# A change to a kernel

A Trainium2 kernel in Tile. Each change is traced through the code before it is run; then its result is given, and at the end why.

## The inputs

The reference program's inputs, by name, type and shape:

~~~text
x: float32 [4, 64, 128, 128]
L0_conv_in_proj_w: float32 [256, 64]
L0_conv_conv_w: float32 [128, 4]
L0_conv_conv_b: float32 [128]
L0_conv_x_proj_w: float32 [36, 128]
L0_conv_dt_proj_w: float32 [128, 4]
L0_conv_dt_proj_b: float32 [128]
L0_conv_A_log: float32 [128, 16]
L0_conv_D: float32 [128]
L0_conv_out_proj_w: float32 [64, 128]
L0_conv_proj_w: float32 [64, 64]
L0_conv_proj_b: float32 [64]
L0_conv_ln_g: float32 [64]
L0_conv_ln_b: float32 [64]
L1_conv_w1: float32 [8, 8, 8]
L1_conv_b1: float32 [8, 8]
L1_conv_w2: float32 [8, 8, 8]
L1_conv_b2: float32 [8, 8]
L2_conv_conv1_w: float32 [64, 64, 3, 3]
L2_conv_conv1_b: float32 [64]
L2_conv_bn1_g: float32 [64]
L2_conv_bn1_b: float32 [64]
L2_conv_bn1_m: float32 [64]
L2_conv_bn1_v: float32 [64]
L2_conv_conv2_w: float32 [64, 64, 3, 3]
L2_conv_conv2_b: float32 [64]
L2_conv_bn2_g: float32 [64]
L2_conv_bn2_b: float32 [64]
L2_conv_bn2_m: float32 [64]
L2_conv_bn2_v: float32 [64]
L2_conv_eca_w: float32 [1, 1, 3]
L3_conv_conv1_w: float32 [64, 64, 3, 3]
L3_conv_conv1_b: float32 [64]
L3_conv_conv2_w: float32 [64, 64, 3, 3]
L3_conv_conv2_b: float32 [64]
L3_conv_ln1_w: float32 [64]
L3_conv_ln1_b: float32 [64]
L3_conv_ln2_w: float32 [64]
L3_conv_ln2_b: float32 [64]
L3_conv_in_proj_w: float32 [256, 64]
L3_conv_conv1d_w: float32 [128, 1, 4]
L3_conv_conv1d_b: float32 [128]
L3_conv_x_proj_w: float32 [132, 128]
L3_conv_dt_proj_w: float32 [128, 4]
L3_conv_dt_proj_b: float32 [128]
L3_conv_A_log: float32 [128, 64]
L3_conv_D_param: float32 [128]
L3_conv_out_proj_w: float32 [64, 128]
L3_conv_fc1_w: float32 [256, 64]
L3_conv_fc1_b: float32 [256]
L3_conv_dw_w: float32 [256, 1, 3, 3]
L3_conv_dw_b: float32 [256]
L3_conv_fc2_w: float32 [64, 256]
L3_conv_fc2_b: float32 [64]
~~~

## The kernel

This version passes the check below. Parts that the changes do not touch are left out, as marked.

~~~python
import math
from contextlib import ExitStack
import numpy as np
import concourse.bass as bass
import concourse.tile as tile
from concourse import mybir
from concourse._compat import with_exitstack
F32 = mybir.dt.float32
AF = mybir.ActivationFunctionType
ALU = mybir.AluOpType
AX = mybir.AxisListType
PSUM = bass.MemoryType.PSUM
DRAM = bass.MemoryType.DRAM
P = 128
B, C, HH, WW = 4, 64, 128, 128
HW = HH * WW
TC = 1024
NH = TC // 512
DI = 128
# ... lines 20 to 25 stand in the diff
RTOL = 10.0 * 128 * 2.0 ** -23
LAMBD = 0.01
def _const_table():
    eye = np.eye(P)
    half = np.kron(np.eye(2), np.ones((C, C)))
    j2 = half / C
    c = np.arange(P)
    shift = [half * (c[:, None] - c[None, :] + 1 == k) for k in range(3)]
    p8, p16, p32 = np.arange(8), np.arange(16), np.arange(32)
    zak = np.kron(np.exp(-2j * np.pi * np.outer(p8, p8) / 8), np.eye(16))
    perm = np.kron(np.eye(8), np.eye(16)[(-p16) % 16])
    ang = 2 * np.pi * np.outer(p16, p16) / 16
    hart = np.kron(np.eye(8), np.cos(ang) + np.sin(ang))
    back = np.einsum(
        "pm,rn->prmn",
        np.exp(-2j * np.pi * np.outer(p8, p8) / 8) / np.sqrt(8.0),
        np.exp(-1j * ang),
    ).reshape(P, P) / (16.0 * np.sqrt(8.0))
    back = np.concatenate([back, back], axis=1)
    k32 = 2 * np.pi * np.outer(p32, p32) / 32
    cos, sin = np.tile(np.cos(k32), (4, 1)), np.tile(np.sin(k32), (4, 1))
    n, y = c[:, None] // SIZE, c[None, :] // SIZE
    dist = (SIZE * ((y - n) % NUM) + c[None, :] % SIZE - P / 2.0) ** 2
    side = np.arange(64, P + 1)[None, :]
    parts = {
        "eye": eye,
        "cent": eye - j2,
        "j2": j2,
        "neye": -eye,
        "sel": np.tile(np.eye(DD), (NQ, 1)),
# ... lines 56 to 72 left out
        "iarea": np.repeat(1.0 / (side * side), P, axis=0),
        "ones": np.ones((P, P)),
    }
    off, at = {}, 0
    for k, v in parts.items():
        off[k] = (at, at + v.shape[1])
# ... lines 79 to 84 stand in the diff
    def __init__(self, nc, pool, cst, upto=None):
        w = _OFF[upto][1] if upto else _CONST.shape[1]
        self.t = pool.tile([P, w], F32, name="cst")
        nc.sync.dma_start(self.t, cst[:, :w])
    def __getattr__(self, k):
        a, b = _OFF[k]
        return self.t[:, a:b]
def _dup(nc, pool, ap, name, eng=None):
    t = pool.tile([P, ap.shape[1]], F32, name=name)
    for h in range(2):
        (eng or nc.sync).dma_start(t[64 * h : 64 * (h + 1)], ap)
    return t
def _rstd(nc, out, in_, eps):
    nc.scalar.activation(out, in_, AF.Ln, bias=eps)
    nc.scalar.activation(out, out, AF.Exp, scale=-0.5)
class _Mamba:
    def __init__(self, ctx, tc, K, nst, w, units):
        nc = self.nc = tc.nc
        self.tc = tc
        self.K, self.nst, self.ng, self.units = K, nst, nst // NQ, units
        cp = self.cp = ctx.enter_context(tc.tile_pool(name="mc", bufs=1))
# ... lines 106 to 112 stand in the diff
            cw = cp.tile([P, DI], F32, name=f"cw{k}")
            for h in range(2):
                nc.sync.dma_start(
                    cw[64 * h : 64 * (h + 1)],
                    w["conv_wT"][2 * k + h : 2 * k + h + 1, :].to_broadcast([64, DI]),
                )
            nc.vector.tensor_mul(cw, wx, cw)
            self.taps.append(cw)
        self.wz = cp.tile([P, DI], F32, name="wz")
        nc.vector.memset(self.wz, 0.0)
        nc.sync.dma_start(self.wz[64:], w["in_wT"][:, DI:])
        self.wbc = cp.tile([P, 2 * nst], F32, name="wbc")
        nc.sync.dma_start(self.wbc, w["xp_bcT"])
        self.spread = {}
        for g in sorted({u[1] for u in units if u[0] == "D"}):
            s = self.spread[g] = cp.tile([P, P], F32, name=f"spread{g}")
            nc.vector.tensor_copy(
                s.rearrange("p (q e) -> p q e", q=NQ),
                self.wbc[:, NQ * g : NQ * (g + 1)].unsqueeze(2).to_broadcast([P, NQ, DD]),
            )
        xpd = cp.tile([4, DI], F32, name="xpd")
        nc.sync.dma_start(xpd, w["xp_dt"])
        dtw = cp.tile([4, DI], F32, name="dtw")
        nc.sync.dma_start(dtw, w["dt_wT"])
        pm = self.pm()
        nc.tensor.matmul(pm[:, :DI], xpd, dtw, start=True, stop=True)
        self.wdt = cp.tile([P, DI], F32, name="wdt")
        nc.vector.tensor_copy(self.wdt, pm[:, :DI])
        cols = {}
        for k in ("conv_b", "dt_b", "D"):
            cols[k] = cp.tile([P, 1], F32, name=f"col_{k}")
# ... lines 144 to 237 stand in the diff
            n = NQ * g + q
# ... lines 239 to 271 stand in the diff
            c["no"] = i
            mine = [{"c": c, "kind": u[0], "g": u[1], "js": u[2:] or tuple(range(ND))} for u in self.units]
            for k, u in enumerate(mine):
                later = {j for v in mine[k + 1 :] for j in v["js"]}
                u |= {"hc": {}, "first": k == 0, "stop": set(u["js"]) - later, "end": k + 1 == len(mine)}
                u["at"] = len(its)
                its += [(u, j) for j in u["js"]]
                u["last"] = len(its) - 1
            us += mine
# ... lines 281 to 287 stand in the diff
            if u["kind"] == "D":
                last_mul[u["c"]["no"], j] = u["at"]
        upto = [0.0]
        for u, _ in its:
# ... lines 292 to 300 stand in the diff
                    break
                row = ND * c["no"] + j
                if k == "dl":
                    free = row < 5 or nexp > last_exp[divmod(row - 5, ND)]
                else:
# ... lines 306 to 351 stand in the diff
                if not todo:
                    if nmul == len(groups) or groups[nmul]["c"]["no"] > ready:
                        break
                    if nmul > 1 and groups[nmul - 2]["last"] > i:
                        break
                    v = groups[nmul]
                    v["bxT"], todo, one = self._scaled(v["c"], v["g"])
                    nmul += 1
# ... lines 360 to 374 stand in the diff
                hs, das.pop(i), bxs.pop(i), 0.0 if u["c"].get("reset") else st, ALU.mult, ALU.add
            )
            nc.gpsimd.tensor_copy(st, hs[:, TC - 1 : TC])
# ... lines 378 to 420 stand in the diff
    units = [("D", 0, 0, 1), ("A", 2), ("D", 0, 2, 3), ("A", 3), ("D", 1, 0, 1), ("D", 1, 2, 3)]
    m = _Mamba(ctx, tc, K, 16, w, units)
    cp, wp = m.cp, m.wp
    eps = cp.tile([P, 1], F32, name="eps")
    nc.vector.memset(eps, 1e-5)
    pw = cp.tile([64, 64], F32, name="pw")
    nc.sync.dma_start(pw, w["proj_w"])
    ow = cp.tile([64, DI], F32, name="ow")
    nc.sync.dma_start(ow, w["out_w"])
    pb = cp.tile([64, 1], F32, name="pb")
    nc.sync.dma_start(pb, w["proj_b"])
    pm = m.pm()
    nc.tensor.matmul(pm[:64, :64], pw, K.cent[:64, :64], start=True, stop=True)
    m1 = cp.tile([64, 64], F32, name="m1")
    nc.vector.tensor_copy(m1, pm[:64, :64])
    pm = m.pm()
    nc.tensor.matmul(pm[:, :64], ow, m1, start=True, stop=True)
    woT = cp.tile([P, 64], F32, name="woT")
    nc.vector.tensor_copy(woT, pm[:, :64])
    cent2 = cp.tile([64, P], F32, name="cent2")
    for h in range(2):
        nc.vector.tensor_copy(cent2[:, 64 * h : 64 * (h + 1)], K.cent[:64, :64])
    pm = m.pm()
    nc.tensor.matmul(pm[:, :1], cent2, pb, start=True, stop=True)
    ob = cp.tile([P, 1], F32, name="ob")
    nc.vector.tensor_copy(ob, pm[:, :1])
# ... lines 447 to 456 stand in the diff
        for h, back in ((0, 3), (1, 2)):
            rows = S[64 * h : 64 * (h + 1)]
            lead = min(back, max(0, back - t0))
            if lead:
                if b:
                    nc.sync.dma_start(rows[:, :lead], x[b - 1, :, HW - lead :])
                else:
                    nc.gpsimd.memset(rows[:, :lead], 0.0)
            nc.sync.dma_start(rows[:, lead:], x[b, :, t0 - back + lead : t0 - back + TC + 2])
# ... lines 466 to 502 stand in the diff
    R = 32
    with tc.tile_pool(name="sob", bufs=2) as sp, tc.tile_pool(name="sobc", bufs=1) as sc, tc.tile_pool(
        name="sobp", bufs=1, space=PSUM
    ) as pp:
        best = sc.tile([P, B, HH // R], F32, name="best")
        for b in range(B):
            img = x1[b].rearrange("c (h r w) -> (c h) r w", h=2, w=C)
            for k in range(HH // R):
                r0 = k * R
                X = sp.tile([P, R + 2, C + 2], F32, name="X", tag="X")
                lo, hi = max(r0 - 1, 0), min(r0 + R + 1, HH)
                at = lo - (r0 - 1)
                nc.gpsimd.memset(X[:, :, 0:1], 0.0)
                nc.gpsimd.memset(X[:, :, C + 1 : C + 2], 0.0)
                if at:
                    nc.gpsimd.memset(X[:, 0:1, :], 0.0)
                if hi < r0 + R + 1:
                    nc.gpsimd.memset(X[:, R + 1 : R + 2, :], 0.0)
                nc.sync.dma_start(X[:, at : at + hi - lo, 1 : C + 1], img[:, lo:hi, :])
                up, mid, dn = X[:, 0:R, :], X[:, 1 : R + 1, :], X[:, 2 : R + 2, :]
                v = sp.tile([P, R, C + 2], F32, name="v", tag="v")
                nc.gpsimd.tensor_add(v, up, dn)
                nc.vector.scalar_tensor_tensor(v, mid, 2.0, v, ALU.mult, ALU.add)
# ... lines 526 to 531 left out
                nc.vector.scalar_tensor_tensor(gy, d[:, :, 1 : C + 1], 2.0, gy, ALU.mult, ALU.add)
# ... lines 533 to 545 left out
def _dual_window(tc, K, lm, nscale, r4):
    nc = tc.nc
    with ExitStack() as ctx:
        cp = ctx.enter_context(tc.tile_pool(name="dw", bufs=1))
        ip = ctx.enter_context(tc.tile_pool(name="dwi", bufs=2))
# ... lines 551 to 557 left out
        nc.scalar.activation(win, K.kcol, AF.Exp, scale=nscale)
# ... lines 559 to 575 left out
        nc.tensor.matmul(pr, K.perm, ph, start=True, stop=True)
# ... lines 577 to 604 left out
        tr = col("tr", 2)
# ... lines 606 to 610 left out
        nc.tensor.matmul(pt, K.ones, tr, start=True, stop=True)
# ... lines 612 to 621 left out
        X = ip.tile([P, 2, P], F32, name="X", tag="X")
# ... lines 623 to 625 left out
        for _ in range(NS_SIGN):
# ... lines 627 to 635 left out
            X = ip.tile([P, 2, P], F32, name="X", tag="X")
# ... lines 637 to 644 left out
        A = cp.tile([P, P], F32, name="A")
        nc.vector.scalar_tensor_tensor(A, pk[:, 0, :], 0.5, qi, ALU.mult, ALU.add)
        X = A
        for _ in range(NS_INV):
# ... lines 649 to 655 left out
            X = ip.tile([P, P], F32, name="Xi", tag="Xi")
# ... lines 657 to 661 left out
        nc.tensor.matmul(pu, X, c, start=True, stop=True)
# ... lines 663 to 676 left out
def layer1(ctx, tc, K, w, x1, x2):
# ... lines 678 to 682 left out
    nc.scalar.activation(lm, mg, AF.Ln, scale=20.0 / (HH * WW))
    nscale = cp.tile([P, 1], F32, name="nscale")
    nc.scalar.activation(nscale, lm, AF.Exp, scale=0.5)
# ... lines 686 to 704 left out
    nc.scalar.activation(hmf, K.dist, AF.Exp, scale=nscale)
# ... lines 706 to 725 left out
    xp = ctx.enter_context(tc.tile_pool(name="l1x", bufs=2))
    wp = ctx.enter_context(tc.tile_pool(name="l1w", bufs=1))
    pa = ctx.enter_context(tc.tile_pool(name="l1p", bufs=4, space=PSUM))
    MU = P // G
    for b in range(B):
        X = xp.tile([P, HH, C], F32, name="X1", tag="X1")
        nc.sync.dma_start(X, x1[b].rearrange("c (h r w) -> (c h) r w", h=2, w=C))
        for g in range(NG):
# ... lines 734 to 745 left out
            for k0 in range(0, G, 8):
                p = ps().rearrange("p (k n) -> p k n", k=8)
                for k in range(8):
                    rows = slice((k0 + k) * MU, (k0 + k + 1) * MU)
# ... lines 750 to 764 left out
            xs = wp.tile([P, G, P], F32, name="xs", tag="xs")
# ... lines 766 to 836 left out
def layer2_convs3(ctx, tc, K, w, w3, x2, x3, t3):
    nc = tc.nc
    cp = ctx.enter_context(tc.tile_pool(name="l2c", bufs=1))
    wp = ctx.enter_context(tc.tile_pool(name="l2w", bufs=3))
# ... lines 841 to 848 left out
    eps = cp.tile([P, 1], F32, name="eps2")
# ... lines 850 to 852 left out
        g, b, m, v, cb = (
            _dup(nc, cp, w[k], f"{k}_") for k in (f"bn{i}_g", f"bn{i}_b", f"bn{i}_m", f"bn{i}_v", f"c{i}_b")
        )
# ... lines 856 to 868 left out
    bufs = []
# ... lines 870 to 876 left out
    a, bb = bufs
    ain, bin_ = (t[:, 1 : HH + 1, 1 : WW + 1] for t in bufs)
    def into(dst, func, scale, bias):
        def done(i, r, h, p):
            at = slice(64 * h, 64 * (h + 1))
            nc.scalar.activation(
# ... lines 883 to 885 left out
                scale=scale if isinstance(scale, float) else scale[at],
                bias=bias[at],
            )
        return done
    NSUM = HH // 2 + 1
    for pr in range(B // 2):
# ... lines 892 to 906 left out
        sq = wp.tile([P, NSUM], F32, name="sq", tag="sq")
        nc.vector.tensor_tensor_scan(sq, K.ones[:, :NSUM], add, 0.0, ALU.mult, ALU.add)
        nc.vector.tensor_mul(sq, sq, K.iarea)
        py = sm.tile([P, NSUM], F32, name="py", tag="py")
        nc.tensor.matmul(py, band, sq, start=True, stop=True)
        sg = wp.tile([P, NSUM], F32, name="sg", tag="sg")
        nc.scalar.activation(sg, py, AF.Sigmoid)
        nc.vector.tensor_mul(sg, sg, sq)
        gate = wp.tile([P, 1], F32, name="gate", tag="gate")
        nc.vector.tensor_reduce(gate, sg, AX.X, ALU.add)
        nc.vector.tensor_scalar_mul(gate, gate, 1.0 / NSUM)
        for r in range(0, HH, 8):
            rows = slice(r, r + 8)
            res = wp.tile([P, 8, WW], F32, name="res2", tag="res2")
            nc.sync.dma_start(res, img2[:, rows, :])
            nc.vector.scalar_tensor_tensor(res, ain[:, rows, :], gate, res, ALU.mult, ALU.add)
            nc.scalar.activation(ain[:, rows, :], res, AF.Relu)
            nc.sync.dma_start(img3[:, rows, :], ain[:, rows, :])
        _conv(tc, cv, wts[2], a, into(bin_, AF.Relu, 1.0, bias3[0]))
        tok = t3[2 * pr : 2 * pr + 2].rearrange("b c (r w) -> (b c) r w", w=WW)
        stage = {}
        def store(i, r, h, p):
            at = slice(64 * h, 64 * (h + 1))
            if r % 16 == 0 and i == 0:
                stage["t"] = wp.tile([P, 16, WW], F32, name="tok", tag="tok", bufs=2)
# ... lines 932 to 935 left out
                nc.sync.dma_start(tok[:, r - 12 : r + 4, :], stage["t"])
        _conv(tc, cv, wts[3], bb, store)
@with_exitstack
def layer3_mamba(ctx, tc, K, w, t3, x3, s3, n3):
    nc = tc.nc
    units = []
    for k in range(10):
        units += [("D", k // 2, 2 * (k % 2), 2 * (k % 2) + 1), ("A", 5 + k)]
    m = _Mamba(ctx, tc, K, 64, w, units + [("A", 15)])
    cp = m.cp
    eps = cp.tile([P, 1], F32, name="eps3")
    nc.vector.memset(eps, 1e-5)
    woT = cp.tile([P, 64], F32, name="woT")
# ... lines 949 to 957 stand in the diff
        X = c["X"] = m.t("X", 1)
        if t0:
            nc.sync.dma_start(X[:64], t3[b, :, t0 - 1 : t0 - 1 + TC])
        else:
            nc.gpsimd.memset(X[:64, 0:1], 0.0)
            nc.sync.dma_start(X[:64, 1:], t3[b, :, : TC - 1])
        nc.sync.dma_start(X[64:], t3[b, :, t0 : t0 + TC])
    def ahead(c):
        if c is chunks[0]:
            load(c)
        t0 = c["at"][1]
        S = m.t("S", 1, TC + 2)
        if t0:
            nc.gpsimd.tensor_copy(S[:, :2], tail)
# ... lines 972 to 1018 stand in the diff
    R = 16
    HR = (R + 2) // 2
    NK = R // 8
    half = [slice(64 * h, 64 * (h + 1)) for h in range(2)]
    cp = ctx.enter_context(tc.tile_pool(name="ffc", bufs=1))
    wp = ctx.enter_context(tc.tile_pool(name="ffw", bufs=2))
    hp = ctx.enter_context(tc.tile_pool(name="ffp", bufs=1, space=PSUM))
    dp = ctx.enter_context(tc.tile_pool(name="ffd", bufs=2, space=PSUM))
    op = ctx.enter_context(tc.tile_pool(name="ffo", bufs=1, space=PSUM))
# ... lines 1028 to 1043 left out
    for k in range(9):
        for h in range(2):
            nc.vector.tensor_scalar(
                diag[half[h], k, :], K.eye[half[h], half[h]], dww[half[h], 0, k : k + 1], None, ALU.mult
            )
    b2 = _dup(nc, cp, w["fc2_b"], "fc2b_")
    def first(b, r0, H):
# ... lines 1051 to 1063 left out
        for t in range(2):
# ... lines 1065 to 1071 left out
            for q in range(0, HR, 3):
# ... lines 1073 to 1077 left out
                for h in range(2):
                    a, e = max(q, rng[h][0]), min(q + 3, rng[h][1])
                    nc.scalar.activation(
# ... lines 1081 to 1083 left out
                        bias=b1[:, t : t + 1],
# ... lines 1085 to 1087 left out
    H = {}
    for _ in first(*strips[0], H):
        pass
    for n, (b, r0) in enumerate(strips):
# ... lines 1092 to 1094 left out
        H = {}
        ahead = first(*strips[n + 1], H) if n + 1 < len(strips) else iter(())
# ... lines 1097 to 1108 left out
        nc.scalar.activation(g1, g1, AF.Gelu, bias=dwb1)
        g0 = [wp.tile([P, NK, 4, WW], F32, name=f"g0{i}", tag=f"g0{i}") for i in range(2)]
        for kk in range(NK):
            pd = [dp.tile([P, 4, WW], F32, name=f"pd{i}", tag=f"pd{i}") for i in range(2)]
            for k in range(9):
# ... lines 1114 to 1124 left out
                if k % 3 == 2:
                    next(ahead, None)
            for i in range(2):
                nc.scalar.activation(g0[i][:, kk], pd[i], AF.Gelu, bias=dwb[:, i : i + 1])
        for _ in ahead:
            pass
        o = wp.tile([P, NK, 4, WW], F32, name="o3", tag="o3")
# ... lines 1132 to 1145 left out
        for q in range(R // 4):
            nc.sync.dma_start(oimg[:, r0 + 4 * q : r0 + 4 * q + 4, :], o[half[q % 2], q // 2])
def _col(v):
    return v.reshape(-1, 1)
def _mamba_weights(i, pre, conv_w, conv_b, dt_b, d):
# ... lines 1151 to 1157 stand in the diff
        "xp_bcT": xp[r:].T,
        "dt_wT": i[pre + "dt_proj_w"].T,
        "dt_b": _col(dt_b),
        "D": _col(d),
        "A_log": i[pre + "A_log"],
    }
def _weights(i):
    a, c, d = "L0_conv_", "L2_conv_", "L3_conv_"
# ... lines 1166 to 1172 stand in the diff
    }
    w1 = _layer1_weights(*(i["L1_conv_" + k] for k in ("w1", "b1", "w2", "b2")))
    def conv(v):
        return v.transpose(1, 2, 3, 0).reshape(C, 9, C)
    w2 = {"c1": conv(i[c + "conv1_w"]), "c2": conv(i[c + "conv2_w"]), "eca": i[c + "eca_w"].reshape(1, 3)}
    for k in "12":
        w2[f"c{k}_b"] = _col(i[f"{c}conv{k}_b"])
        for s in "gbmv":
            w2[f"bn{k}_{s}"] = _col(i[f"{c}bn{k}_{s}"])
    w3 = _mamba_weights(i, d, i[d + "conv1d_w"], i[d + "conv1d_b"], i[d + "dt_proj_b"], i[d + "D_param"])
# ... lines 1183 to 1189 stand in the diff
    }
    for k in ("ln1_w", "ln1_b", "ln2_w", "ln2_b", "fc1_b", "dw_b", "fc2_b"):
        w3[k] = _col(i[d + k])
    w3["c1_b"], w3["c2_b"] = _col(i[d + "conv1_b"]), _col(i[d + "conv2_b"])
    return {"l0": w0, "l1": w1, "l2": w2, "l3": w3}
@with_exitstack
def kernel_body(ctx, tc, w, cst, x, out):
    nc = tc.nc
    dp = ctx.enter_context(tc.tile_pool(name="dram", bufs=1, space=DRAM))
# ... lines 1199 to 1201 left out
    for upto, layer, *of in (
        ("sel", layer0, w["l0"], x, x1),
        (None, layer1, w["l1"], x1, x2),
        (None, layer2_convs3, w["l2"], w["l3"], x2, x3, t3),
        ("sel", layer3_mamba, w["l3"], t3, x3, s3, n3),
        ("eye", layer3_ffn, w["l3"], n3, s3, out),
    ):
        with tc.tile_pool(name="const", bufs=1) as kp:
            layer(tc, _Consts(nc, kp, cst, upto), *of)
def kernel(**inputs):
    import concourse.bacc as bacc
    from concourse.bass_utils import run_bass_kernel_spmd
    i = {k: np.asarray(v) for k, v in inputs.items()}
    nc = bacc.Bacc("TRN2", target_bir_lowering=False, num_devices=1)
    arrays = {}
    def given(name, a):
        arrays[name] = np.ascontiguousarray(a)
        return nc.dram_tensor(name, a.shape, F32, kind="ExternalInput").ap()
# ... lines 1220 to 1230 left out
~~~

## The check

Each version is built for the chip and then run in the instruction-level simulator with its race detector on. The run must end, and the outputs must be finite and agree with the reference within bounds. A version can fail by a data race, a semaphore race, a deadlock, NaN or inf, wrong values, a read of memory that it has not written, or a refusal by the build. The simulator fills memory that was never written with NaN and refuses most reads of bytes that still belong to an earlier tile. Tile gives a tile its slot at its first write; tiles of one tag take their slots in the order in which the code first writes them, while other ready work may be reordered; a deadlock over slots is found when the kernel is built.

## Change 1, to the kernel above

~~~diff
--- before.py
+++ after.py
@@ -20,6 +20,8 @@
 NUM, SIZE = 4, 32
 NQ, DD = 4, 32
 ND = DI // DD
+NB = TC // P
+_PERM = np.arange(DI).reshape(DD, ND).T.reshape(-1)
 SET6 = "natural_log_exp_and_others"
 G = 16
 NS_SIGN, NS_INV, N_SQUARE = 44, 36, 12
@@ -79,6 +81,7 @@
         at += v.shape[1]
     return np.concatenate(list(parts.values()), axis=1).astype(np.float32), off
 _CONST, _OFF = _const_table()
+_COLS = [slice(512 * h, 512 * (h + 1)) for h in range(NH)]
 def _halves(ap, t0):
     return [ap[:, t0 + 512 * h : t0 + 512 * (h + 1)] for h in range(NH)]
 class _Consts:
@@ -106,7 +109,8 @@
         self.wp = ctx.enter_context(tc.tile_pool(name="mw", bufs=2))
         self.dram = ctx.enter_context(tc.tile_pool(name="md", bufs=2, space=DRAM))
         self.bp = ctx.enter_context(tc.tile_pool(name="mb", bufs=1, space=PSUM))
-        self.misc = ctx.enter_context(tc.tile_pool(name="mm", bufs=2, space=PSUM))
+        self.misc = ctx.enter_context(tc.tile_pool(name="mm", bufs=1, space=PSUM))
+        self.prev, self.seen = {}, None
         wx = _dup(nc, cp, w["in_wT"][:, :DI], "wx")
         self.taps = []
         for k in range(2):
@@ -144,94 +148,109 @@
             nc.sync.dma_start(cols[k], w[k])
         self.conv_b, self.dt_b = cols["conv_b"], cols["dt_b"]
         self.dD = cp.tile([P, P], F32, name="dD")
-        nc.vector.tensor_scalar(self.dD, K.eye, cols["D"], None, ALU.mult)
+        nc.vector.tensor_scalar(
+            self.dD.rearrange("p (j e) -> p j e", j=ND),
+            K.eye.rearrange("p (e j) -> p j e", j=ND),
+            cols["D"],
+            None,
+            ALU.mult,
+        )
         self.A = cp.tile([P, ND, self.ng], F32, name="A")
         with nc.allow_non_contiguous_dma(reason="the states on the partitions"):
             for q in range(NQ):
                 for j in range(ND):
                     nc.sync.dma_start(
                         self.A[DD * q : DD * (q + 1), j, :],
-                        w["A_log"][DD * j : DD * (j + 1), :].rearrange("e (g q) -> e g q", q=NQ)[:, :, q],
+                        w["A_log"].rearrange("(e j) (g q) -> j q e g", j=ND, q=NQ)[j, q],
                     )
         nc.scalar.activation(self.A, self.A, AF.Exp)
         nc.vector.tensor_scalar_mul(self.A, self.A, -1.0)
         self.state = cp.tile([P, ND, self.ng], F32, name="state")
     def pm(self):
-        return self.misc.tile([P, 512], F32, name="pm", tag="pm")
-    def mm(self, pairs):
+        return self.misc.tile([P, TC], F32, name="pm", tag="pm")
+    def piece(self, *steps):
+        yield "piece", len(steps)
         pm = self.pm()
-        for i, (l, r) in enumerate(pairs):
-            self.nc.tensor.matmul(pm, l, r, start=i == 0, stop=i == len(pairs) - 1)
+        for i, step in enumerate(steps):
+            for out, l, r, start, stop in step:
+                self.nc.tensor.matmul(out(pm), l, r, start=start, stop=stop)
+            yield "left", len(steps) - 1 - i
         return pm
+    def halves(self, *pairs):
+        return self.piece(
+            *(
+                [(lambda pm, k=k: pm[: l.shape[1], k], l, r[:, k], i == 0, i == len(pairs) - 1)]
+                for k in _COLS
+                for i, (l, r) in enumerate(pairs)
+            )
+        )
+    def pin(self):
+        ins = self.nc.cur_bb.bb.instructions
+        n = len(ins)
+        while n and ins[n - 1] is not self.seen:
+            n -= 1
+        for i in ins[n:]:
+            if i.engine in self.prev:
+                self.tc.add_manual_dep(
+                    i,
+                    self.prev[i.engine],
+                    mybir.DependencyInfo(mybir.DependencyClass.NoSync, mybir.DependencyReason.DATA),
+                    reason="order",
+                )
+            self.prev[i.engine] = i.name
+        self.seen = ins[-1]
     def t(self, name, bufs=None, w=TC):
         return self.wp.tile([P, w], F32, name=name, tag=name, bufs=bufs)
     def tmp(self, name):
         return self.wp.tile([P, TC], F32, name=name, tag="tmp", bufs=6)
     def prepare(self, c, S, before_silu=None):
         nc, K, nst = self.nc, self.K, self.nst
-        cols = [slice(512 * h, 512 * (h + 1)) for h in range(NH)]
         xc, sz = c["xc"], c["sz"] = self.t("xc"), self.t("sz")
-        for h in range(NH):
-            a = 512 * h
-            pm = self.mm([(self.taps[0], S[:, a : a + 512]), (self.taps[1], S[:, a + 2 : a + 514])])
-            nc.scalar.activation(xc[:, cols[h]], pm, AF.Identity, bias=self.conv_b)
-        yield
-        for h in range(NH):
-            pm = self.mm([(self.wz, S[:, 512 * h + 2 : 512 * h + 514])])
-            at = nc.scalar.copy(sz[:, cols[h]], pm)
-        tc = self.tc
-        with tc.high_priority():
-            if before_silu:
-                at = before_silu(at)
-            for t in (xc, sz):
-                with tc.issue_after(at.ins):
-                    at = nc.scalar.activation(t, t, AF.Silu)
-            with tc.issue_after(at.ins):
-                nc.scalar.preload_act_table_set(SET6)
-        yield
+        pm = yield from self.halves((self.taps[0], S[:, :TC]), (self.taps[1], S[:, 2:]))
+        nc.scalar.activation(xc, pm, AF.Identity, bias=self.conv_b)
+        pm = yield from self.halves((self.wz, S[:, 2:]))
+        nc.scalar.copy(sz, pm)
+        if before_silu:
+            before_silu()
+        for t in (xc, sz):
+            nc.scalar.activation(t, t, AF.Silu)
+        nc.scalar.preload_act_table_set(SET6)
+        yield "wait", 2
         pos, e, l, u = (self.tmp(k) for k in ("pos", "e", "l", "u"))
-        for h in range(NH):
-            pm = self.mm([(self.wdt, xc[:, cols[h]])])
-            nc.scalar.activation(e[:, cols[h]], pm, AF.Abs, bias=self.dt_b)
-            nc.scalar.activation(pos[:, cols[h]], pm, AF.Relu, bias=self.dt_b)
-        yield
+        pm = yield from self.halves((self.wdt, xc))
+        nc.scalar.activation(e, pm, AF.Abs, bias=self.dt_b)
+        nc.scalar.activation(pos, pm, AF.Relu, bias=self.dt_b)
         nc.scalar.activation(e, e, AF.Exp, scale=-1.0)
         nc.scalar.activation(l, e, AF.Ln, bias=1.0)
         nc.gpsimd.tensor_scalar(u, e, 1.0, 1.0, ALU.add, ALU.subtract)
+        pm = yield from self.halves((self.wbc[:, nst:], xc))
         cr = self.tmp("cr")
-        for h in range(NH):
-            pm = self.pm()
-            nc.tensor.matmul(pm[:nst], self.wbc[:, nst:], xc[:, cols[h]], start=True, stop=True)
-            nc.scalar.copy(cr[:nst, cols[h]], pm[:nst])
+        nc.scalar.copy(cr[:nst], pm[:nst])
         c["C"] = self.dram.tile([nst, TC], F32, name="c2", tag="c2")
         nc.sync.dma_start(c["C"], cr[:nst])
-        yield
-        for h in range(NH):
-            k = cols[h]
-            pm = self.mm([(K.eye, pos[:, k]), (K.eye, e[:, k]), (K.eye, l[:, k]), (K.neye, u[:, k])])
-            nc.scalar.copy(pos[:, k], pm)
-        d2 = self.dram.tile([2, DI, TC], F32, name="d2", tag="d2")
+        BT = c["BT"] = self.wp.tile([P, NB, nst], F32, name="BT", tag="BT")
+        block = [
+            (lambda pm, k=k: pm[:, nst * k : nst * (k + 1)], xc[:, P * k : P * (k + 1)], self.wbc[:, :nst], True, True)
+            for k in range(NB)
+        ]
+        pm = yield from self.piece(block[: NB // 2], block[NB // 2 :])
+        nc.scalar.copy(BT.rearrange("p k n -> p (k n)"), pm[:, : nst * NB])
+        pm = yield from self.halves((K.eye, pos), (K.eye, e), (K.eye, l), (K.neye, u))
+        nc.scalar.copy(pos, pm)
+        d2 = c["d2"] = self.dram.tile([2, DI, TC], F32, name="d2", tag="d2")
+        c["dl"], c["du"] = {}, {}
         nc.sync.dma_start(d2[0], pos)
         du = self.tmp("dus")
         nc.gpsimd.tensor_mul(du, pos, xc)
         nc.sync.dma_start(d2[1], du)
-        c["d2"], c["dl"], c["du"] = d2, {}, {}
-        yield
-        BT = c["BT"] = self.wp.tile([P, TC // P, nst], F32, name="BT", tag="BT")
+        yield "wait", 2
+        duT = c["duT"] = self.wp.tile([P, NB, DI], F32, name="duT", tag="duT")
+        yield "piece", 1
         pm = self.pm()
-        for k in range(TC // P):
-            nc.tensor.matmul(
-                pm[:, nst * k : nst * (k + 1)], xc[:, P * k : P * (k + 1)], self.wbc[:, :nst], start=True, stop=True
-            )
-        nc.scalar.copy(BT.rearrange("p k n -> p (k n)"), pm[:, : nst * (TC // P)])
-        yield
-        duT = c["duT"] = self.wp.tile([P, TC // P, DI], F32, name="duT", tag="duT")
-        for h in range(NH):
-            pm = self.pm()
-            for k in range(4):
-                nc.tensor.transpose(pm[:, P * k : P * (k + 1)], du[:, P * (4 * h + k) : P * (4 * h + k + 1)], K.eye)
-            nc.scalar.copy(duT[:, 4 * h : 4 * (h + 1), :].rearrange("p k d -> p (k d)"), pm)
-        yield
+        for k in range(NB):
+            nc.tensor.transpose(pm[:, P * k : P * (k + 1)], du[:, P * k : P * (k + 1)], K.eye)
+        yield "left", 0
+        nc.scalar.copy(duT.rearrange("p k d -> p (k d)"), pm)
     def _C(self, c, g):
         t = self.t("cb", 3)
         for q in range(NQ):
@@ -239,33 +258,34 @@
             self.nc.sync.dma_start(t[DD * q : DD * (q + 1)], c["C"][n : n + 1, :].to_broadcast([DD, TC]))
         return t
     def _B(self, c, g):
-        return [self.mm([(self.spread[g], c["xc"][:, 512 * h : 512 * (h + 1)])]) for h in range(NH)]
+        pm = self.pm()
+        for k in _COLS:
+            self.nc.tensor.matmul(pm[:, k], self.spread[g], c["xc"][:, k], start=True, stop=True)
+        return pm
     def _scaled(self, c, g):
         nc = self.nc
-        t = self.wp.tile([P, TC // P, ND, NQ, DD], F32, name="bxT", tag="bxT")
+        t = self.wp.tile([P, NB, NQ, DD, ND], F32, name="bxT", tag="bxT")
         def one(k, q):
-            nc.scalar.activation(
-                t[:, k, :, q, :],
-                c["duT"][:, k, :].rearrange("p (j e) -> p j e", j=ND),
-                AF.Copy,
-                scale=c["BT"][:, k, NQ * g + q : NQ * g + q + 1],
-            )
-        return t, [(k, q) for k in range(TC // P) for q in range(NQ)], one
-    def _sums(self, u):
+            n = NQ * g + q
+            nc.scalar.activation(t[:, k, q].rearrange("p e j -> p (e j)"), c["duT"][:, k, :], AF.Copy, scale=c["BT"][:, k, n : n + 1])
+        return t, [(k, q) for k in range(NB) for q in range(NQ)], one
+    def _sums(self, u, h):
         nc, K, c = self.nc, self.K, u["c"]
-        cols = [slice(512 * h, 512 * (h + 1)) for h in range(NH)]
-        if u["first"]:
+        if u["first"] and h == 0:
             c["y"] = self.bp.tile([P, TC], F32, name="y", tag="y")
-        for k in cols:
-            if u["first"]:
+            for k in _COLS:
                 for j in range(ND):
                     e = slice(DD * j, DD * (j + 1))
                     nc.tensor.matmul(c["y"][e, k], self.dD[:, e], c["xc"][:, k], start=True, stop=False)
-            for j, hc in u["hc"].items():
-                nc.tensor.matmul(
-                    c["y"][DD * j : DD * (j + 1), k], K.sel, hc[:, k], start=False, stop=j in u["stop"]
-                )
-    def run(self, chunks, ahead, behind, early):
+        for j, hc in u["hc"].items():
+            nc.tensor.matmul(
+                c["y"][DD * j : DD * (j + 1), _COLS[h]],
+                K.sel,
+                hc[:, _COLS[h]],
+                start=False,
+                stop=j in u["stop"],
+            )
+    def run(self, chunks, ahead, behind, budget):
         nc = self.nc
         its, us = [], []
         for i, c in enumerate(chunks):
@@ -281,7 +301,6 @@
         n = len(its)
         per = n // len(chunks)
         groups = [u for u in us if u["kind"] == "A"]
-        pairs = [u for u in us if u["kind"] == "D"]
         last_exp, last_mul = {}, {}
         for i, (u, j) in enumerate(its):
             last_exp[u["c"]["no"], j] = i
@@ -292,9 +311,43 @@
             upto.append(upto[-1] + (1.0 if u["kind"] == "A" else 1.55))
         reps = [(k, c, j) for c in chunks for k in ("dl", "du") for j in range(ND)]
         das, bxs = {}, {}
-        nexp = nmul = nC = nB = 0
+        nexp = nmul = nC = 0
         todo, credit = [], 0.0
-        owed, tail = [], iter(())
+        owed, full = [], None
+        feeds = []
+        def step(f, i):
+            f[1:] = next(f[0], ("end", 0)), i
+            if f[1][0] == "end":
+                feeds.remove(f)
+        def started(gen, i):
+            f = [gen, None, i]
+            feeds.append(f)
+            step(f, i)
+            return f
+        def finished(f):
+            while f in feeds:
+                step(f, 0)
+        def holding():
+            return next((f for f in feeds if f[1][0] == "left"), None)
+        def beside(i, left, last):
+            while True:
+                f = holding()
+                if f and (not f[1][1] or (left <= 0 and not last)):
+                    return
+                if not f:
+                    f = next(
+                        (
+                            f
+                            for f in feeds
+                            if not (f[1][0] == "wait" and i < f[2] + f[1][1])
+                            and not (f[1][0] == "piece" and (left <= 0 or (last and f[1][1] > left)))
+                        ),
+                        None,
+                    )
+                    if not f:
+                        return
+                left -= f[1][0] != "wait"
+                step(f, i)
         def replicated(i):
             for k, c, j in list(reps):
                 if "d2" not in c:
@@ -306,46 +359,40 @@
                     free = c["no"] == 0 or last_mul[c["no"] - 1, j] <= i
                 if free:
                     reps.remove((k, c, j))
-                    rows = c["d2"][k == "du", DD * j : DD * (j + 1), :]
+                    rows = c["d2"][k == "du"].rearrange("(e j) t -> j e t", j=ND)[j]
                     t = c[k][j] = self.t(k, 5) if k == "dl" else self.t(f"du{j}", 1)
                     for q in range(NQ):
                         nc.sync.dma_start(t[DD * q : DD * (q + 1)], rows)
-        def transposed(i):
-            v, j = its[i]
-            bx = bxs[i] = self.bp.tile([P, TC], F32, name="bx", tag="bx", bufs=2)
-            for k in range(TC // P):
-                nc.tensor.transpose(
-                    bx[:, P * k : P * (k + 1)], v["bxT"][:, k, j].rearrange("p q e -> p (q e)"), self.K.eye
-                )
         for _ in ahead(chunks[0]):
             pass
         replicated(-1)
-        if pairs[0]["at"] == 0:
-            pairs[0]["bb"] = self._B(chunks[0], pairs[0]["g"])
-            nB = 1
+        its[0][0]["bb"] = self._B(chunks[0], its[0][0]["g"])
+        self.pin()
+        front = None
         for i, (u, j) in enumerate(its):
-            if i % per == 0:
-                k = u["c"]["no"] + 1
-                side = ahead(chunks[k]) if k < len(chunks) else iter(())
-            if i % per == per - early:
-                for _ in side:
-                    pass
+            if i % per == 0 and u["c"]["no"] + 1 < len(chunks):
+                front = started(ahead(chunks[u["c"]["no"] + 1]), i)
+            if i % per == per - 4:
+                finished(front)
                 replicated(i - 1)
-            ready = u["c"]["no"] + (i % per >= per - early)
+            ready = u["c"]["no"] + (i % per >= per - 4)
+            f = holding()
+            if f and not f[1][1]:
+                step(f, i)
             while nC < len(us) and us[nC]["at"] <= i + 6 and us[nC]["c"]["no"] <= ready:
                 if nC > 2 and us[nC - 3]["last"] >= i:
                     break
                 us[nC]["cb"] = self._C(us[nC]["c"], us[nC]["g"])
                 nC += 1
-            while nexp < min(n, i + 3) and its[nexp][1] in its[nexp][0]["c"].get("dl", ()):
+            while nexp < min(n, i + 4) and its[nexp][1] in its[nexp][0]["c"].get("dl", ()):
                 v, k = its[nexp]
-                das[nexp] = self.t("da", 3)
+                das[nexp] = self.t("da", 4)
                 nc.scalar.activation(das[nexp], v["c"]["dl"][k], AF.Exp, scale=self.A[:, k, v["g"] : v["g"] + 1])
                 nexp += 1
             left, slope = len(todo), 0.0
             for v in groups[max(nmul - 1, 0) : nmul + 2]:
                 if v["c"]["no"] <= ready and v["at"] > i:
-                    left += 0 if "bxT" in v else NQ * TC // P
+                    left += 0 if "bxT" in v else NQ * NB
                     slope = max(slope, left / (upto[max(v["at"] - 1, i + 1)] - upto[i]))
             credit += slope * (upto[i + 1] - upto[i])
             while credit >= 0.5:
@@ -360,15 +407,23 @@
                 one(*todo.pop(0))
                 credit -= 1.0
             credit = min(credit, 0.5)
+            if full and full[0] <= i:
+                started(behind(full[1], self.gated(full[1])), i)
+                full = None
             if u["kind"] == "D" and i == u["at"]:
                 for k in range(2):
-                    bxs[i + k] = self.bp.tile([P, TC], F32, name="bx", tag="bx", bufs=2)
-                for h in range(NH):
-                    s = slice(512 * h, 512 * (h + 1))
-                    for k in range(2):
-                        nc.vector.tensor_mul(bxs[i + k][:, s], u["c"]["du"][u["js"][k]][:, s], u["bb"][h])
-            if i + 1 < n and its[i + 1][0]["kind"] == "A":
-                transposed(i + 1)
+                    bx = bxs[i + k] = self.bp.tile([P, TC], F32, name="bx", tag="bx", bufs=2)
+                    nc.vector.tensor_mul(bx, u["c"]["du"][u["js"][k]], u["bb"])
+            v, k = its[i + 1] if i + 1 < n else (None, None)
+            pair = v and v["kind"] == "D" and v["at"] == i + 1
+            if pair:
+                v["bb"] = self._B(v["c"], v["g"])
+            elif v and v["kind"] == "A":
+                bx = bxs[i + 1] = self.bp.tile([P, TC], F32, name="bx", tag="bx", bufs=2)
+                for b in range(NB):
+                    nc.tensor.transpose(
+                        bx[:, P * b : P * (b + 1)], v["bxT"][:, b, :, :, k].rearrange("p q e -> p (q e)"), self.K.eye
+                    )
             hs = self.t("hs", 8)
             st = self.state[:, j, u["g"] : u["g"] + 1]
             nc.vector.tensor_tensor_scan(
@@ -378,43 +433,41 @@
             nc.gpsimd.tensor_mul(hs, hs, u["cb"])
             u["hc"][j] = hs
             if i == u["last"]:
-                owed.append(u)
-            while owed and (owed[0]["last"] + 2 <= i or i + 1 == n):
-                v = owed.pop(0)
-                self._sums(v)
-                if v["end"]:
-                    for _ in tail:
-                        pass
-                    tail = behind(v["c"])
-                    next(tail)
+                owed += [(i + 3, u, h) for h in range(NH)]
+            while owed and not full and (owed[0][0] <= i or i + 1 == n):
+                _, v, h = owed.pop(0)
+                self._sums(v, h)
+                if v["end"] and h == NH - 1:
+                    full = i + 2, v["c"]
+                if i + 1 < n:
+                    break
+            if not pair:
+                v = its[min(i + 2, n - 1)][0]
+                beside(i, budget[u["kind"]], v["kind"] == "D" and v["at"] == i + 2)
             replicated(i)
-            free = nB == 0 or pairs[nB - 1]["at"] <= i
-            if free and nB < len(pairs) and pairs[nB]["at"] - 2 <= i and pairs[nB]["c"]["no"] <= ready:
-                if nB == 0 or pairs[nB - 1]["at"] < i:
-                    pairs[nB]["bb"] = self._B(pairs[nB]["c"], pairs[nB]["g"])
-                    nB += 1
-                    free = False
-            if free and next(side, self) is self:
-                next(tail, None)
-        for _ in tail:
-            pass
+            self.pin()
+        for f in list(feeds):
+            finished(f)
+        finished(started(behind(chunks[-1], self.gated(chunks[-1])), n))
     def gated(self, c):
         yg = self.tmp("yg")
         self.nc.vector.tensor_mul(yg, c["y"], c["sz"])
         return yg
     def project(self, wT, y, plus=None):
-        pm = self.pm()
+        steps = []
         for h in range(NH):
             rows = slice(64 * h, 64 * (h + 1))
+            step = [(lambda pm, r=rows: pm[r, :512], wT, y[:, _COLS[h]], plus is None, True)]
             if plus is not None:
-                self.nc.tensor.matmul(pm[rows], self.K.eye[:, rows], plus, start=True, stop=False)
-            self.nc.tensor.matmul(
-                pm[rows], wT, y[:, 512 * h : 512 * (h + 1)], start=plus is None, stop=True
-            )
-        return pm
+                step.insert(0, (lambda pm, r=rows: pm[r, :512], self.K.eye[:, rows], plus, True, False))
+            steps.append(step)
+        return self.piece(*steps)
     def rstd(self, sq, eps):
-        pv = self.mm([(self.K.j2, sq)])
-        _rstd(self.nc, sq, pv, eps)
+        w = sq.shape[1]
+        pm = yield from self.piece(
+            *([(lambda pm, a=a: pm[:, a : a + 512], self.K.j2, sq[:, a : a + 512], True, True)] for a in range(0, w, 512))
+        )
+        _rstd(self.nc, sq, pm[:, :w], eps)
 @with_exitstack
 def layer0(ctx, tc, K, w, x, x1):
     nc = tc.nc
@@ -447,10 +500,9 @@
     lng = _dup(nc, cp, w["ln_g"], "lng")
     lnb = _dup(nc, cp, w["ln_b"], "lnb")
     finish = []
-    def flush(at=None):
+    def flush():
         while finish:
-            at = finish.pop(0)(at)
-        return at
+            finish.pop(0)()
     def load(c):
         b, t0 = c["at"]
         S = c["S"] = m.t("S", 1, TC + 2)
@@ -466,37 +518,32 @@
     def ahead(c):
         if c is chunks[0]:
             load(c)
-        for n, _ in enumerate(m.prepare(c, c["S"], flush)):
-            if n == 2 and c is not chunks[-1]:
+        for n, said in enumerate(m.prepare(c, c["S"], flush)):
+            yield said
+            if n == 10 and c is not chunks[-1]:
                 load(chunks[c["no"] + 1])
-            yield
-    def behind(c):
-        yg = m.gated(c)
-        yield
+    def behind(c, yg):
         c["res"] = m.t("res", 1, 512)
         for h, src in enumerate(_halves(x[c["at"][0]], c["at"][1])):
             nc.sync.dma_start(c["res"][64 * h : 64 * (h + 1)], src)
-        pm = m.project(woT, yg)
+        yield "wait", 1
+        pm = yield from m.project(woT, yg)
         pc = m.t("pc", 1, 512)
-        nc.scalar.activation(pc, pm, AF.Identity, bias=ob)
+        nc.scalar.activation(pc, pm[:, :512], AF.Identity, bias=ob)
         o = m.t("o", 2, 512)
-        nc.scalar.activation(o, pm, AF.Square, bias=ob)
-        yield
-        m.rstd(o, eps)
-        yield
+        nc.scalar.activation(o, pm[:, :512], AF.Square, bias=ob)
+        yield "wait", 1
+        yield from m.rstd(o, eps)
         nc.gpsimd.tensor_mul(o, pc, o)
-        yield
-        def last(at):
-            with tc.issue_after(at.ins) if at else ExitStack():
-                at = nc.scalar.activation(o, o, AF.Silu, scale=lng, bias=lnb)
+        def last():
+            nc.scalar.activation(o, o, AF.Silu, scale=lng, bias=lnb)
             nc.gpsimd.tensor_add(o, o, c["res"])
             b, t0 = c["at"]
             for h, dst in enumerate(_halves(x1[b], t0)):
                 nc.sync.dma_start(dst, o[64 * h : 64 * (h + 1)])
-            return at
         finish.append(last)
     chunks = [{"at": divmod(i * TC, HW), "reset": i == 0} for i in range(B * HW // TC)]
-    m.run(chunks, ahead, behind, 2)
+    m.run(chunks, ahead, behind, {"A": 2, "D": 4})
     flush()
 def _gradients(ctx, tc, K, x1, out):
     nc = tc.nc
@@ -949,9 +996,12 @@
     nc.sync.dma_start(woT, w["out_wT"])
     g1, b1, g2, b2 = (_dup(nc, cp, w[k], f"{k}_") for k in ("ln1_w", "ln1_b", "ln2_w", "ln2_b"))
     def centred(x, out):
-        pm = m.mm([(K.cent, x)])
-        nc.scalar.copy(out[0], pm)
-        nc.scalar.activation(out[1], pm, AF.Square)
+        w = x.shape[1]
+        pm = yield from m.piece(
+            *([(lambda pm, a=a: pm[:, a : a + 512], K.cent, x[:, a : a + 512], True, True)] for a in range(0, w, 512))
+        )
+        nc.scalar.copy(out[0], pm[:, :w])
+        nc.scalar.activation(out[1], pm[:, :w], AF.Square)
     tail = cp.tile([P, 2], F32, name="tail")
     def load(c):
         b, t0 = c["at"]
@@ -972,47 +1022,40 @@
         else:
             nc.gpsimd.memset(S[:, :2], 0.0)
         xs, sq = m.tmp("nxc"), m.tmp("nsq")
-        cols = [slice(512 * h, 512 * (h + 1)) for h in range(NH)]
-        for k in cols:
-            centred(c["X"][:, k], (xs[:, k], sq[:, k]))
-        yield
-        for k in cols:
-            m.rstd(sq[:, k], eps)
+        yield from centred(c["X"], (xs, sq))
         if c is not chunks[-1]:
             load(chunks[c["no"] + 1])
-        yield
+        yield "wait", 1
+        yield from m.rstd(sq, eps)
         nc.gpsimd.tensor_mul(xs, xs, sq)
         nc.gpsimd.tensor_scalar(S[:, 2:], xs, g1, b1, ALU.mult, ALU.add)
         if not t0:
             nc.gpsimd.memset(S[:64, 2:3], 0.0)
         nc.gpsimd.tensor_copy(tail, S[:, TC:])
-        yield
+        yield "wait", 4
         yield from m.prepare(c, S)
-    def behind(c):
-        yg = m.gated(c)
+    def behind(c, yg):
         b, t0 = c["at"]
         tr, xr = m.t("tr", 1, 512), m.t("xr", 1, 512)
         for h in range(NH):
             nc.sync.dma_start(tr[64 * h : 64 * (h + 1)], _halves(t3[b], t0)[h])
             nc.sync.dma_start(xr[64 * h : 64 * (h + 1)], _halves(x3[b], t0)[h])
-        yield
-        pm = m.project(woT, yg, tr)
-        nc.scalar.copy(tr, pm)
-        yield
+        yield "wait", 2
+        pm = yield from m.project(woT, yg, tr)
+        nc.scalar.copy(tr, pm[:, :512])
         nc.gpsimd.tensor_add(xr, xr, tr)
+        yield "wait", 1
         xs, o = m.t("ncr", 1, 512), m.t("o", 1, 512)
-        centred(tr, (xs, o))
-        yield
-        m.rstd(o, eps)
-        yield
+        yield from centred(tr, (xs, o))
+        yield "wait", 1
+        yield from m.rstd(o, eps)
         nc.gpsimd.tensor_mul(o, xs, o)
         nc.gpsimd.tensor_scalar(o, o, g2, b2, ALU.mult, ALU.add)
         for h in range(NH):
             nc.sync.dma_start(_halves(s3[b], t0)[h], xr[64 * h : 64 * (h + 1)])
             nc.sync.dma_start(_halves(n3[b], t0)[h], o[64 * h : 64 * (h + 1)])
-        yield
     chunks = [{"at": (b, t0), "reset": t0 == 0} for b in range(B) for t0 in range(0, HW, TC)]
-    m.run(chunks, ahead, behind, 4)
+    m.run(chunks, ahead, behind, {"A": 1, "D": 2})
 @with_exitstack
 def layer3_ffn(ctx, tc, K, w, n3, s3, out):
     nc = tc.nc
@@ -1151,7 +1194,7 @@
     r = i[pre + "dt_proj_w"].shape[1]
     xp = i[pre + "x_proj_w"]
     return {
-        "in_wT": i[pre + "in_proj_w"].T,
+        "in_wT": np.concatenate([i[pre + "in_proj_w"][:DI], i[pre + "in_proj_w"][DI:][_PERM]]).T,
         "conv_wT": conv_w.reshape(DI, 4).T,
         "conv_b": _col(conv_b),
         "xp_dt": xp[:r],
@@ -1166,7 +1209,7 @@
     w0 = _mamba_weights(i, a, i[a + "conv_w"], i[a + "conv_b"], i[a + "dt_proj_b"], i[a + "D"])
     w0 |= {
         "proj_w": i[a + "proj_w"],
-        "out_w": i[a + "out_proj_w"],
+        "out_w": i[a + "out_proj_w"][:, _PERM],
         "proj_b": _col(i[a + "proj_b"]),
         "ln_g": _col(i[a + "ln_g"]),
         "ln_b": _col(i[a + "ln_b"]),
@@ -1183,7 +1226,7 @@
     w3 |= {
         "c1": conv(i[d + "conv1_w"]),
         "c2": conv(i[d + "conv2_w"]),
-        "out_wT": i[d + "out_proj_w"].T,
+        "out_wT": i[d + "out_proj_w"][:, _PERM].T,
         "fc1_wT": i[d + "fc1_w"].T,
         "fc2_wT": i[d + "fc2_w"].T,
         "dw_w": i[d + "dw_w"].reshape(-1, 9),
~~~

### Trace

1. The hunks in order.
- Constants: `NB` = 8; `_PERM[32j+e]` = 4e+j; `_COLS` is two 512-column slices.
- `mm` pool: PSUM, bufs 2 to 1; `prev`, `seen` added.
- `dD`, `A`: channel order permuted. `pm` grows to [P, 1024], two banks. New `piece`, `halves`, `pin`. `prepare` uses whole-width reads, moves `BT` earlier, and yields tagged steps.
- `_B` gives one `pm`; `bxT` becomes [P, NB, NQ, DD, ND]; `_sums` goes by half.
- `run`: feed scheduler (`beside`, `holding`), `da` 3 to 4 slots, permuted `rows`, `_B` one trip ahead, `full` delays `gated`.
- `project`, `rstd` and `centred` become generators over tag `pm`; `ahead` and `behind` yield tagged steps.
- Weights: z half of `in_wT`, `out_w`, `out_wT` permuted.

2. Space. PSUM: `y` 2 banks, `bx` 2 × 2, `pm` 1 × 2, total 8 of 8, as before (2 × 1 for `pm`). Each matmul writes 512 columns or fewer inside one bank; `BT` blocks are 16 or 64 columns and divide 512. SBUF grows by one `da` slot, 4096 bytes per partition. Layer 3 pool `mw` in KiB: xc 8, sz 8, tmp 24, BT 4, duT 8, cb 12, bxT 32, dl 20, du 16, da 16, hs 32, X 4, S 4, four 512-wide tiles 8, about 196. Constants add about 10, giving about 206, near the roughly 208 KiB that the Trainium skill, "SBUF — State Buffer", gives as usable. In bytes, `mw` is 200,736 with S padded to 4128. `cp`: wx, two cw, wz, wbc, five spread, xpd, dtw, wdt, dD are 14 × 512 = 7168; A and state 512; woT 256; nine small columns at 32 = 288; sum 8224. `cst` up to `sel` is 4 × 512 + 128 = 2176. The total is 211,136 against about 212,800, so it fits by about 1,700 bytes.

3. Permutation. Row 32j+e of `y` must be channel 4e+j. `dD[p, 32j+e]` = eye[p, 4e+j]·D[p], so the matmul gives D·xc of channel 4e+j. `A[.., j]` takes `A_log` row 4e+j; `rows` takes `d2` row 4e+j. `bxT[:, k, q]` flattened `(e j)` holds channel 4e+j at (e, j); the slice `[:, b, :, :, k]` has e step 4, q step 128 = 32 × 4, so `(q e)` merges to one step of 4. `sz` row r is channel `_PERM[r]` through `wz`, and `woT` row r is column `_PERM[r]`. All six agree.

4. Can two pieces interleave on the single `pm` slot? In `beside`, `f = holding()` is served first and no other feed starts while one holds. `_B` does not pass through `piece`, so is a feed ever holding before `v["bb"] = self._B(...)` at trip i? At trip i−1 `last` is true. A new piece starts only if `f[1][1] <= left`; a held one continues to `("left", 0)` because the early return needs `not last`. Layer 3, `left` 1: a piece of 2 does not start. At the top of trip i, `if f and not f[1][1]: step(f, i)` issues its readers. The slot is free in code order before `_B`.

5. Is `bb` read before the next `pm`? On a pair trip `beside` is skipped. At trip i+1 the `tensor_mul(bx, du, u["bb"])` lines come before that trip's `beside`. Trip i itself: was `beside` at i−1 skipped? Only if i−1 was also a pair trip, and D units are at least 2 apart. Layer 0 has D at 0, 6, 12, 14 of 16 (and 16): trips 11, 13, 15 skip, trips 10, 12, 14 run with `last`. No overlap arises.

6. `finished(front)` steps a feed without looking at `holding()`. Layer 0 calls it at i%16 = 12; trip 10 had `last`, the top of 11 cleared the holder, 11 skipped `beside`. But trip 11 issued `_B` for the unit at 12, and its readers, the two `tensor_mul`, are written later in trip 12, after `finished(front)`. If `front` still has a piece at trip 12, it writes a new `pm` while `bb` awaits its readers. This needs the count in step 7.

7. Layer 0, first chunk, front only, budgets A 2, D 4. Pieces: 4, 2, wait 2, 2, 2, 2, 8, wait 2, 1. Trip 0, `left` 4: four steps, return at `("left", 0)`. Trip 1: top issues `xc`; piece 2 done. Trip 2: top reaches wait 2 at i = 2. Trip 4 (`last`, left 2): the wait step is free, piece 2 done. Trip 5: top only. Trip 6: piece 2. Trip 7: `BT` piece. Trip 8: two of 8; trip 9: two more; trip 10, `last`: the remaining four. Trip 11: top reaches `("wait", 2)`; `beside` skipped; `_B` issued. Trip 12: `finished(front)` runs `yield "piece", 1`, `pm = self.pm()`, eight transposes, `nc.scalar.copy(duT..., pm)`. The suspicion holds already in chunk 0.

8. Is that a cycle? The transposes need the slot, released after the two VectorE `tensor_mul` of trip 12. `pin` chains each engine in code order. The multiplies need `bb` (PE, earlier), `du` tiles of the current chunk (earlier DMAs), and two `bx` slots. Those last held `bxs[10]` and `bxs[11]`, read by scans at trips 10 and 11, which depend on transposes written before. On VectorE before the multiplies in trip 12 only `gated` could stand, needing `y` sums written earlier. Nothing there waits on the new transposes or on ScalarE work behind the `duT` copy. The first multiply of trip 12 therefore runs, the slot frees, and the transposes follow. No cycle, provided the scans at 10 and 11 had `das`, written at trips 7 and 8.

9. Layer 3: per = 10 × 2 + 11 × 4 = 64, `finished` at 60, inside the A units at 56 to 63. A `behind` feed could hold there only if still alive; it starts near trip 5 with pieces 2, 1, 1 and ends long before.

10. Tag `tmp`, 6 slots. Layer 0 first writes: e, pos, l, u, cr, dus, plus `yg` at about trip 5. Seven per chunk; `yg` reuses a slot of the previous chunk. `dus` may need the slot of e, freed by the 8-step piece, earlier in code.

11. `y`, one slot. `while owed and not full` blocks the next chunk's `start=True` sums until `gated` is written. One sum per trip against 12 per 16 trips keeps up. `hs` has 8 slots: unit A at 2 to 5 is summed at 8 and 9, with the first sums delayed to 5 and 6; `hs[10]` reuses `hs[2]`, read by trip 9. `hs[9]` reuses `hs[1]`, read at 6. At the boundary `hs[14]` is summed at trips 18, 19 and reused at 22.

12. `load` at n = 10: yields 0 to 4, then 5 to 7, so both readers of `S` precede it. `res` and `o`: `last` is flushed in the next front at trip 2, before `behind` rewrites `res` at trip 5, if `behind` finished. By step 7's budget, `behind` competes with front, and front is first in `feeds`. It gets trips 12 and 14 and ends by the top of 15. After the loop the last two `finish` entries could collide on `res`; the second last was not flushed, since the last chunk starts no front. `last` of chunk 62 is appended during chunk 63 and runs only at `flush()`, after `behind(chunks[-1])` writes `res` and `o`. `res` has one slot: its DMA on the sync queue waits for `tensor_add(o, o, res)` of chunk 62. The store DMAs of 62 follow it in code order, and the add needs only the Silu. Layer 0 calls no `pin` after the loop. Likely no cycle.

13. Weighing: values, space and accumulation flags close. The riskiest access is the `duT` transposes claiming `pm` while `bb` is unread; the pinned VectorE multiplies do not depend on them, which closes it. A slot deadlock under `pin` remains the main residual risk. The forecast is a pass.

Verdict before the run: it passes the check (chance of passing: 62 in 100).

### Result

The version deadlocked.

~~~text
DeadlockException: Deadlock detected!
Tile sz_773 (needed by I-831, InstTensorCopy from kernel.py::212) is waiting for a slot of tag 'sz' (without tag= or offset=, a tile's tag is its name) of pool 'mw' (bufs=2); all of that tag's slots are held by sz_173, sz_290.
Tile cb_946 (needed by I-947, InstDMACopy from kernel.py::258) is waiting for a slot of tag 'cb' (without tag= or offset=, a tile's tag is its name) of pool 'mw' (bufs=3); all of that tag's slots are held by cb_716, cb_774, cb_835.
If the tiles on a line above must be live at the same time, raise bufs= for their tag or give some of them another tag.
  line 1270, in kernel: with tile.TileContext(nc) as tc:
~~~

## Trying a fix

`sz_773`, the chunk-2 tile, is first written by I-831 at the top of trip 18. Both slots are held: `sz_290` is chunk 1's, and `sz_173` is chunk 0's until `gated`. The last sums of chunk 0 fall in trips 18 and 19, and `full = i + 2, v["c"]` puts `gated` in trip 21. There `yg` takes its `tmp` slot after `e` and `pos`, which `pin` holds behind I-831 on ScalarE: a cycle. `cb_946`, asked for in trip 22, only waits for `cb_716`, read through trip 21. The delayed `gated` under `pin` set it off. Layer 0 needs a third `sz` slot; a later front would crowd trip 12. The same slip: in the last chunk, with no front, `behind` rewrites `res` before `last` is issued. It must flush first.

~~~diff
--- before.py
+++ after.py
@@ -206,5 +206,5 @@
     def prepare(self, c, S, before_silu=None):
         nc, K, nst = self.nc, self.K, self.nst
-        xc, sz = c["xc"], c["sz"] = self.t("xc"), self.t("sz")
+        xc, sz = c["xc"], c["sz"] = self.t("xc"), self.t("sz", 3 if before_silu else 2)
         pm = yield from self.halves((self.taps[0], S[:, :TC]), (self.taps[1], S[:, 2:]))
         nc.scalar.activation(xc, pm, AF.Identity, bias=self.conv_b)
@@ -524,4 +524,5 @@
                 load(chunks[c["no"] + 1])
     def behind(c, yg):
+        flush()
         c["res"] = m.t("res", 1, 512)
         for h, src in enumerate(_halves(x[c["at"][0]], c["at"][1])):
~~~

With three slots, `sz` of chunk 3 is written in trip 34 and reuses a slot read in trip 21. Layer 0 grows by 4096 bytes, to about 207,500 of about 212,800. Layer 3 keeps two: its copy comes in trip 13 of a chunk, after `gated` in trip 5. The added `flush` finds work only for the last two chunks, where its Silu lies among pinned Exp work. The residual risk is `pm` in trip 12, or a value fault hidden so far. Chance of passing: 77 in 100.

The patched version passed the check.

The pass confirms that a third `sz` slot ends the wait. It costs layer 0 4096 bytes per partition and keeps the whole change. The patched version was not run on a chip. "It must flush first" is not shown by the pass. Of the two late Silus, chunk 61's lies "among pinned Exp work"; chunk 62's comes after layer 0's last `pin`.

## Why change 1 failed

A pinned program is safe over slots when its code order never asks for more live tiles of a tag than `bufs` allows. In the kernel before the change, `owed[0]["last"] + 2 <= i` and `next(tail)` wrote `gated` at trip 17, ahead of that trip's `next(side, self)` and so of the new `sz`. Two slots were enough there, and without `pin` ScalarE work was not chained in code order.

On a chip. The build stops while the instructions are being ordered, so no program exists and nothing reaches a chip.

The trace in hindsight. No step counted the slots of `sz`. Step 2 lists "sz 8" only as space, step 7 passes the write with "Trip 2: top reaches wait 2", and step 10 places "`yg` at about trip 5". Together they show three tiles live against `bufs=2`. Step 10 checked that `yg` finds a free slot, not that it follows `e` in write order.

Step 5 omits that trip 5 also skips `beside` and that trip 4 runs with `last`. Step 12 sees `last` of chunk 62 left for the end, but not that `last` of chunk 61 is also unissued when chunk 62 rewrites `res` at trip 5 of the final chunk, inside the pinned loop. The `duT` claim on `pm` (steps 6 to 8) stands in the patched version and did not block its build.

To carry over. When a change delays the last reader of a per-chunk tile in a software pipeline, or brings the next write forward, set down for every tag the trip of the first write and of the last read and count live tiles against `bufs`, unchanged tags included. Where a write precedes the reader that frees its slot, follow everything that the reader waits for, the order of its engine and the write order of its output's tag included.
